# A change to a kernel

A Trainium2 kernel in raw Bass. Each change is traced through the code before it is run; then its result is given, and at the end why.

## The inputs

The reference program's inputs, by name, type and shape:

~~~text
x: float32 [3125, 256]
src: int32 [50000]
dst: int32 [50000]
L0_gnn_W: float32 [256, 256]
L0_gnn_att_src: float32 [8, 32]
L0_gnn_att_dst: float32 [8, 32]
L0_gnn_bias: float32 [256]
L0_gnn_gamma: float32 [256]
L0_gnn_beta: float32 [256]
L0_ffn_router_w: float32 [8, 256]
L0_ffn_w1: float32 [8, 682, 256]
L0_ffn_w2: float32 [8, 256, 682]
L0_ffn_w3: float32 [8, 682, 256]
L1_gnn_W: float32 [256, 256]
L1_gnn_b: float32 [256]
L1_ffn_W_fx: float32 [256, 512]
L1_ffn_b_fx: float32 [512]
L1_ffn_W_x: float32 [256, 512]
L1_ffn_b_x: float32 [512]
L1_ffn_W_slice: float32 [64, 64]
L1_ffn_b_slice: float32 [64]
L1_ffn_W_q: float32 [64, 64]
L1_ffn_W_k: float32 [64, 64]
L1_ffn_W_v: float32 [64, 64]
L1_ffn_W_out: float32 [512, 256]
L1_ffn_b_out: float32 [256]
L1_ffn_temperature: float32 [1, 8, 1, 1]
~~~

## The kernel

This version passes the check below. Parts that the changes do not touch are left out, as marked.

~~~python
from contextlib import ExitStack
import numpy as np
import concourse.bass as bass
from concourse import mybir
F32 = mybir.dt.float32
F32R = mybir.dt.float32r
I32 = mybir.dt.int32
U32 = mybir.dt.uint32
ALU = mybir.AluOpType
ACT = mybir.ActivationFunctionType
AX = mybir.AxisListType.X
N, C, E = 3125, 256, 50000
P, NT = 125, 25
TB = 5
H, D = 8, 32
EP = 128
ET = 392
SB = 14
NB = ET // SB
Q, J = 98, 4
XW = C + H
RW = C + 2 * H
NO_ROW = ET * EP
NO_CHAIN = ET
BIG = 3e38
EPS = 1e-5
class Steps:
    def __init__(self, sem):
        self.sem, self.n, self.turn = sem, 0, None
# ... lines 30 to 33 left out
    def loop(self, turn, k):
        self.turn, self.k, self.first = turn, k, self.n
    def end(self, turns):
        assert self.n - self.first == self.k, (self.n - self.first, self.k)
        self.n, self.turn = self.first + self.k * turns, None
class Kernel:
    def __init__(self, nc, ctx, out, arrays):
        self.nc, self.ctx, self.out, self.a = nc, ctx, out, arrays
        self.opened = None
        self.steps = {e: Steps(self.sem(f"{e}_steps")) for e in ("pe", "act", "dve", "pool")}
    def sb(self, name, shape, dt=F32, ctx=None):
        return (ctx or self.ctx).enter_context(self.nc.sbuf_tensor(name, shape, dt))
    def sem(self, name):
        s = self.nc.semaphore(name)
        if self.opened is None:
            return self.ctx.enter_context(s)
        self.opened.append(self.layer.enter_context(s))
        return self.opened[-1]
# ... lines 52 to 64 left out
        return self.nc.dram_tensor(name, shape, dt, kind=SCRATCH).ap()
SCRATCH = "Internal"
def setup(k):
# ... lines 68 to 73 stand in the diff
    k.rstd = k.sb("rstd", [P, NT])
    k.node = k.sb("node", [P, NT])
    k.deg = k.sb("deg", [P, NT])
    k.main_rows = k.sb("main_row", [128, NT], I32)
    k.chain_rows = k.sb("chain_row", [128, NT], I32)
    k.main_row, k.chain_row = k.main_rows[0:P, :], k.chain_rows[0:P, :]
    k.start_row = k.sb("start_row", [P, NT], I32)
    k.src_e = k.sb("src_e", [EP, ET], I32)
    k.dstq = k.sb("dstq", [Q, J * EP])
# ... lines 83 to 88 stand in the diff
    k.xh_tab = k.dram("xh_tab", [N, XW])
    k.adst_tab = k.dram("adst_tab", [N, H])
    k.adst_edge = k.dram("adst_edge", [ET * EP, H])
    k.gate = k.sb("gate", [P, 2, NT])
    k.places = k.sb("place", [128, 2, NT], I32)
# ... lines 94 to 97 left out
    k.dst_pad = k.dram("dst_pad", [ET * EP])
    k.start_tab = k.dram("start_tab", [N + 1])
    k.parts = k.dram("parts", [ET * EP + 1, RW])
    k.chains = k.dram("chains", [ET + 1, RW])
def tile_of(a, t):
    return a[:, bass.ds(t, 1), :].rearrange("p a c -> p (a c)")
def first_phase(k):
    nc, st = k.nc, k.steps
    ctx = ExitStack()
    with ctx:
        sb = lambda n, s, d=F32: k.sb(n, s, d, ctx)
# ... lines 109 to 114 stand in the diff
        before = sb("before", [P, NT])
        tile = sb("tile", [P, NT])
        tiles_i = sb("tile_i", [128, NT], I32)
# ... lines 118 to 120 left out
        start, end, last = sb("start", [P, NT]), sb("end", [P, NT]), sb("last", [P, NT])
        last_i, has, t0, t1 = sb("last_i", [P, NT], I32), sb("has", [P, NT]), sb("t0", [P, NT]), sb("t1", [P, NT])
# ... lines 123 to 125 left out
        w = sb("w", [128, 2, RW])
        att = sb("att", [128, 2, C])
        prod = sb("prod", [128, 2, C])
# ... lines 129 to 135 stand in the diff
        w_ready = k.sem("w_ready")
        xn_made, xt_turned, xt_made = k.sem("p_xn_made"), k.sem("p_xt_turned"), k.sem("p_xt_made")
# ... lines 138 to 142 left out
        consts = k.sem("consts")
        edges_f = k.sem("edges_f")
        pad_out = k.sem("pad_out")
        turned = k.sem("turned")
# ... lines 147 to 156 left out
        def _(sp):
            sp.wait_ge(padded, 2)
            for a, t in ((k.a["dst"], dstq_i), (k.a["src"], srcq_i)):
                sp.dma_start(t[0:full, :], a[0:full * J * EP].rearrange("(q e) -> q e", e=J * EP)).then_inc(edges_in, 16)
                sp.dma_start(t[full:full + 1, 0:rest], a[full * J * EP:E].rearrange("(q e) -> q e", q=1)).then_inc(edges_in, 16)
            sp.wait_ge(zeroed, 1)
# ... lines 163 to 165 left out
            sp.dma_start(k.dst_pad.rearrange("(q e) -> q e", q=Q), dstq[:, :]).then_inc(pad_out, 16)
            sp.wait_ge(starts_found, 1)
            sp.dma_start(k.start_tab[0:N].rearrange("(t p) -> t p", p=P), start_t[:, :]).then_inc(starts_out, 16)
            sp.dma_start(k.start_tab[N:N + 1].rearrange("(a b) -> a b", a=1), total[:, :]).then_inc(starts_out, 16)
            sp.wait_ge(starts_out, 32)
            sp.dma_start(end_t[:, :], k.start_tab[1:N + 1].rearrange("(t p) -> t p", p=P)).then_inc(ends_in, 16)
            sp.wait_ge(cleared, 16 * H)
            sp.wait_ge(out_done, 32)
        @block.scalar
        def _(act):
            act.dma_start(w[:, :, 0:C], k.a["L0_gnn_W"].rearrange("(a p) c -> p a c", p=128)).then_inc(w_in, 16)
            for i, name in enumerate(("L0_gnn_att_src", "L0_gnn_att_dst")):
                act.dma_start(att[:, i, :], k.a[name].rearrange("(a h) d -> a (h d)", a=1).to_broadcast([128, C])).then_inc(att_in, 16)
# ... lines 179 to 181 left out
            for i in range(NT // TB):
                for s in range(TB):
                    act.wait_ge(xt_turned, i * TB + s + 1 + TB)
                    act.wait_ge(projected, i * TB + s + 1)
                    nc.scalar.copy(xt[:, s, :, :].rearrange("p a n -> p (a n)"), k.ps[s % 3][:, 0:2 * P]).then_inc(xt_made, 1)
            act.wait_ge(taken, NT + TB)
            act.dma_start(k.xh_tab.rearrange("(t p) c -> p t c", p=P), k.xh[:, :, 0:XW]).then_inc(out_done, 16)
            act.dma_start(k.adst_tab.rearrange("(t p) c -> p t c", p=P), k.xh[:, :, XW:RW]).then_inc(out_done, 16)
        @block.gpsimd
        def _(pool):
            me = st["pool"]
# ... lines 193 to 199 stand in the diff
            nc.gpsimd.affine_select(out=k.ident[:, :], in_=k.ident[:, :], compare_op=ALU.not_equal, fill=1.0, base=0,
                                    pattern=[[-1, 128]], channel_multiplier=1)
            nc.gpsimd.iota(k.node[:, :], pattern=[[P, NT]], base=0, channel_multiplier=1,
                           allow_small_or_imprecise_dtypes=True).then_inc(consts, 1)
            pool.wait_ge(tiles_found, 1)
            pool.wait_ge(pad_out, 16)
            for t in range(NT):
                pool.indirect_dma_start(out=windows[:, t, :], out_offset=None, in_=k.dst_pad.rearrange("(a b) -> a b", b=EP),
                                        in_offset=bass.IndirectOffsetOnAxis(ap=tiles_i[:, t:t + 1], axis=0)).then_inc(windows_in, 16)
        @block.tensor
# ... lines 210 to 222 stand in the diff
            pe.wait_ge(w_ready, 1)
            pe.wait_ge(banks_read, 1)
# ... lines 225 to 239 left out
            nc.tensor.transpose(k.ps[0][0:NT, 0:P], start[:, :], k.ident[0:P, 0:P]).then_inc(starts_turned, 1)
            pe.wait_ge(ends_in, 16)
            nc.tensor.transpose(k.ps[1][0:P, 0:NT], end_t[:, :], k.ident[0:NT, 0:NT]).then_inc(ends_turned, 1)
        @block.vector
        def _(dve):
# ... lines 245 to 247 left out
            v.tensor_copy(dstq[:, :], dstq_i[:, :]).then_inc(edges_f, 1)
            dve.wait_ge(edges_f, 1)
            v.tensor_copy(srcq[:, :], srcq_i[:, :]).then_inc(edges_f, 1)
# ... lines 251 to 266 stand in the diff
            me(dve, v.tensor_tensor(k.joins[:, 1:ET], last_b[:, 1:ET], last_b[:, 0:ET - 1], ALU.is_equal))
            dve.wait_ge(consts, 1)
            for t in range(NT):
                v.tensor_scalar(trash[:, t, :], first_b[0:P, :], k.node[:, t:t + 1], None, ALU.is_lt, ALU.add, accum_out=before[:, t:t + 1])
            me(dve, v.memset(total[:, :], float(E)))
# ... lines 272 to 289 left out
            def take_body(i):
                for s in range(TB):
                    dve.wait_ge(projected, i * TB + s + 1 + TB)
                    v.tensor_scalar(tile_of(k.xh, i * TB + s), k.ps[3 + s][0:P, 0:RW], 1.0, None, ALU.mult).then_inc(taken, 1)
# ... lines 294 to 332 left out
    v, me = k.nc.vector, k.steps["dve"]
# ... lines 334 to 347 left out
def spread_phase(k):
    nc, st = k.nc, k.steps
    ctx = ExitStack()
    with ctx:
        sb = lambda n, s, d=F32: k.sb(n, s, d, ctx)
# ... lines 353 to 357 left out
        spread, turned, taken = k.sem("spread"), k.sem("s_turned"), k.sem("s_taken")
# ... lines 359 to 365 left out
        def _(pool):
# ... lines 367 to 369 left out
            for j in range(J):
                pool.indirect_dma_start(out=firsts[:, j, :], out_offset=None, in_=k.adst_tab,
                                        in_offset=bass.IndirectOffsetOnAxis(ap=k.tile_dst[:, j:j + 1], axis=0)).then_inc(firsts_in, 16)
            for t in range(SB):
                pool.indirect_dma_start(out=k.slots[0][0][:, t, :], out_offset=None, in_=k.xh_tab,
                                        in_offset=bass.IndirectOffsetOnAxis(ap=k.src_e[:, t:t + 1], axis=0)).then_inc(k.slots[0][1], 16)
        @block.tensor
        def _(pe):
            pe.wait_ge(spread, H)
            for h in range(H):
# ... lines 380 to 383 left out
                m.then_inc(turned, 1)
        @block.scalar
        def _(act):
            for h in range(H):
                act.wait_ge(turned, h + 1)
                nc.scalar.copy(k.adst_e[:, :, h].rearrange("p (q j) -> p j q", j=J), k.ps[h % 4][:, 0:ET].rearrange("p (j q) -> p j q", j=J)).then_inc(taken, 1)
        @block.vector
        def _(dve):
            v = nc.vector
            dve.wait_ge(sparse_in, 16)
            dve.wait_ge(firsts_in, 16 * J)
            st["dve"](dve, v.tensor_copy(sparse[:, :].rearrange("q (j m) -> q j m", j=J)[:, :, 0:H], firsts[:, :, :]))
            for h in range(H):
                v.tensor_tensor_scan(filled[:, h::H], k.cont_q[:, :], sparse[:, h::H], 0.0, ALU.mult, ALU.add).then_inc(spread, 1)
# ... lines 398 to 525 stand in the diff
                                         start=True, stop=True).then_inc(sums, 1)
        @block.scalar
        def _(act):
            act.sem_inc(taken, BK)
            act.sem_inc(weights_made, 1)
# ... lines 531 to 544 stand in the diff
IP = 2
PAIRS = ET // IP
ITEMS = PAIRS + NT - 1
IB = 7
ITURNS = -(-ITEMS // IB)
ISLOTS = ITURNS * IB
# ... lines 551 to 553 left out
RING = 8
GPAIRS = GB // IP
LAND = 4
class Walk:
    def __init__(self, k, ctx):
# ... lines 559 to 565 stand in the diff
    def scratch(self, ctx):
        sb = lambda n, s, d=F32: self.k.sb(f"walk_{n}", s, d, ctx)
        self.bound, self.pair_row, self.item_row = sb("bound", [NT - 1, 1]), sb("pair_row", [128, PAIRS]), sb("item_row", [128, ISLOTS])
        self.item_col, self.pair_col = sb("item_col", [IHALF, 2]), sb("pair_col", [Q, 2])
# ... lines 570 to 572 left out
        self.pick, self.pair_i = sb("pick", [Q, 2, ISLOTS]), sb("pair_i", [1, ISLOTS], I32)
    def on_pool(self, pool):
        g = self.k.nc.gpsimd
        iota = lambda out, pattern, base, by: g.iota(out, pattern=pattern, base=base, channel_multiplier=by, allow_small_or_imprecise_dtypes=True)
        iota(self.bound[:, :], [[0, 1]], P, P)
# ... lines 578 to 585 stand in the diff
        pe.wait_ge(self.reached, 1)
        t_.matmul(k.ps[1][:, 0:PAIRS], k.ones[0:NT - 1, :], self.past[:, :], start=True, stop=True).then_inc(self.summed, 1)
# ... lines 588 to 590 left out
        m.then_inc(self.spread, 1)
# ... lines 592 to 597 left out
    def on_vector(self, dve):
        k, v, me = self.k, self.k.nc.vector, self.k.steps["dve"]
        dve.wait_ge(self.consts, 1)
        dve.wait_ge(self.lasts, 1)
        v.tensor_scalar(self.past[:, :], k.ps[0][0:NT - 1, IP - 1:ET:IP], self.bound[:, 0:1], None, ALU.is_ge).then_inc(self.reached, 1)
# ... lines 603 to 629 left out
def sum_phase(k):
    nc, st = k.nc, k.steps
    ctx = ExitStack()
    w = k.walk
    with ctx:
        sb = lambda n, s, d=F32: k.sb(f"sum_{n}", s, d, ctx)
        sem = lambda n: k.sem(f"sum_{n}")
        rows = sb("rows", [EP, RING * GPAIRS, IP, C])
        hot = [sb(f"hot{s}", [EP, IB, IP, P]) for s in range(2)]
        rows_in = [k.gather_sem(f"sum_rows_in{s}") for s in range(RING)]
        landed, hot_made, sums, added, lanes = (sem(n) for n in ("landed", "hot_made", "sums", "added", "lanes"))
        lane = k.ps[IB][:, 0:P]
# ... lines 642 to 648 left out
        def _(pool):
            for b in range(GBATCHES):
                if b >= RING:
                    pool.wait_ge(sums, GPAIRS * (b - RING) + GPAIRS - 1 + NT)
                for t in range(GB):
                    at = b * GB + t
                    pool.indirect_dma_start(out=rows[:, at // IP % (RING * GPAIRS), at % IP, :], out_offset=None, in_=k.xn_tab,
                                            in_offset=bass.IndirectOffsetOnAxis(ap=k.src_e[:, at:at + 1], axis=0)).then_inc(rows_in[b % RING], 16)
        @block.tensor
        def _(pe):
            with pe.Fori(0, ITURNS // 2) as i:
                for u in range(2):
                    g = i * 2 + u
                    pe.wait_ge(hot_made, g + 1)
                    for s in range(IB):
                        n = g * IB + s
                        if s % LAND == 0:
                            last = n + min(LAND, IB - s) - 1
                            pe.wait_ge(landed, pe.value_load(w.batch[0:1, bass.ds(last, 1)], min_val=1, max_val=GBATCHES))
# ... lines 668 to 672 left out
                        m.then_inc(sums, 1)
        @block.vector
        def _(dve):
# ... lines 676 to 681 left out
            def add(g, u):
                for s in range(IB):
                    n = g * IB + s
                    node = dve.value_load(w.node[0:1, bass.ds(n, 1)], min_val=0, max_val=NT - 1)
                    dve.wait_ge(sums, n + 1)
# ... lines 687 to 693 stand in the diff
                mark(i * 2 + 1, 1)
                add(i * 2, 0)
# ... lines 696 to 699 left out
            add(ITURNS - 1, 1)
def gather_rows(pool, into, table, row, rows_in):
# ... lines 702 to 751 stand in the diff
            pe.wait_ge(lasts_in, 16)
            for c in range(2):
# ... lines 754 to 785 stand in the diff
            def lay(dst, bank, parts):
                me(dve, v.tensor_copy(dst[:, :].rearrange("p (q j) -> p j q", j=J), k.ps[bank][0:parts, 0:ET].rearrange("p (j q) -> p j q", j=J)))
# ... lines 788 to 821 stand in the diff
    ctx = ExitStack()
    BODIES = NT // TB
    with ctx:
        sb = lambda n, s, d=F32: k.sb(f"gn_{n}", s, d, ctx)
        sem = lambda n: k.sem(f"gn_{n}")
        main = k.mains
        chains = sb("chain", [128, NT, RW])
# ... lines 829 to 836 left out
        vecs_in, gaps, weights, weights_made, own_made, joined, summed, centred, squared, dev, root = (
            sem(n) for n in ("vecs_in", "gaps", "weights", "weights_made", "own_made", "joined", "summed", "centred", "squared", "dev", "root"))
# ... lines 839 to 841 left out
        def _(sp):
            for i, name in enumerate(("L0_gnn_bias", "L0_gnn_gamma", "L0_gnn_beta")):
                sp.dma_start(rowv[:, i, :], k.a[name].rearrange("(a c) -> a c", a=1).to_broadcast([P, C])).then_inc(vecs_in, 16)
# ... lines 845 to 929 left out
        self.made, self.turned, self.kept, self.multiplied, self.taken = (
            k.sem(f"{name}_{n}") for n in ("made", "turned", "kept", "multiplied", "taken"))
# ... lines 932 to 952 left out
    def on_vector(self, dve, fill, take, after=None):
# ... lines 954 to 975 left out
NE, HID = 8, 682
M = 128
NI = (2 * N + NE * (M - 1)) // M
# ... lines 979 to 981 left out
    nc, st = k.nc, k.steps
    ctx = ExitStack()
    with ctx:
        sb = lambda n, s, d=F32: k.sb(f"r_{n}", s, d, ctx)
        sem = lambda n: k.sem(f"r_{n}")
# ... lines 987 to 992 left out
        expert, item, lane = sb("expert", [P, NE]), sb("item", [P, NI]), sb("lane", [P, M])
# ... lines 994 to 997 left out
        before = sb("before", [P, P])
# ... lines 999 to 1128 left out
    ctx = ExitStack()
# ... lines 1130 to 1132 left out
        sb = lambda n, s, d=F32: k.sb(f"w{a}_{n}", s, d, ctx)
        sem = lambda n: k.sem(f"w{a}_{n}")
        raw = [[sb(f"raw{m}{s}", [128, 3, C] if m < 2 else [128, 2, HH]) for s in range(2)] for m in range(3)]
        come = [[sem(f"come{m}{s}") for s in range(2)] for m in range(3)]
        turned, high_made, low_made = sem("turned"), sem("high_made"), sem("low_made")
# ... lines 1138 to 1187 left out
def experts_phase(k, a):
    nc = k.nc
    ctx = ExitStack()
    HH = HB[a + 1] - HB[a]
    BLOCKS = [(b, min(128, HH - 128 * b)) for b in range(-(-HH // 128))]
    X = 4
    with ctx:
        sb = lambda n, s, d=F32: k.sb(f"e{a}_{n}", s, d, ctx)
        sem = lambda n: k.sem(f"e{a}_{n}")
        ix = [sb(f"ix{s}", [M, 1], I32) for s in range(X)]
# ... lines 1198 to 1206 left out
        ix_made, issuing, x_turned, x_high, x_kept = (sem(n) for n in ("ix_made", "issuing", "x_turned", "x_high", "x_kept"))
# ... lines 1208 to 1227 left out
            def load(i, s):
                sp.dma_start(y[s][:, :], rows[bass.ds(i, 1), :, :].rearrange("a p c -> (a p) c")).then_inc(y_in[s], 16)
            def store(i, s, turn):
                sp.wait_ge(y_kept, i + 3)
                sp.dma_start(rows[bass.ds(i, 1), :, :].rearrange("a p c -> (a p) c"), y[s][:, :]).then_inc(y_out[s], 16)
                sp.wait_ge(y_out[s], 16 * turn + 16)
# ... lines 1234 to 1412 left out
    nc, st = k.nc, k.steps
    ctx = ExitStack()
    GROUPS = NT // TB
    with ctx:
        sb = lambda n, s, d=F32: k.sb(f"c_{n}", s, d, ctx)
        sem = lambda n: k.sem(f"c_{n}")
# ... lines 1419 to 1479 left out
HD = 64
# ... lines 1481 to 1483 left out
    nc, st = k.nc, k.steps
    ctx = ExitStack()
    with ctx:
        sb = lambda n, s, d=F32: k.sb(f"n_{n}", s, d, ctx)
        sem = lambda n: k.sem(f"n_{n}")
# ... lines 1489 to 1581 left out
def attention_phase(k):
    nc, st = k.nc, k.steps
    ctx = ExitStack()
    with ctx:
        sb = lambda n, s, d=F32: k.sb(f"t_{n}", s, d, ctx)
        sem = lambda n: k.sem(f"t_{n}")
# ... lines 1588 to 1591 left out
        logit = sb("logit", [P, TB, H, HD])
# ... lines 1593 to 1601 left out
        made, turned, kept, logits, biased, peaked, less, exped, summed, weighed, w_turned, w_kept, added = (
            sem(n) for n in ("made", "turned", "kept", "logits", "biased", "peaked", "less", "exped", "summed", "weighed", "w_turned", "w_kept", "added"))
        mid, mid_pe, mid_act = sem("mid"), sem("mid_pe"), sem("mid_act")
        result, joined, stored = sem("result"), sem("joined"), sem("stored")
        block = ctx.enter_context(nc.Block())
        T, L, X, U = k.ps[0], (k.ps[1], k.ps[2]), k.ps[3], k.ps[4:8]
# ... lines 1608 to 1754 left out
        def _(dve):
# ... lines 1756 to 1806 left out
            for d in range(2):
                rows = slice(64 * d, 64 * d + 64)
# ... lines 1809 to 1815 left out
            for d in range(2):
                rows = slice(64 * d, 64 * d + 64)
# ... lines 1818 to 1831 left out
def build(nc, out, **arrays):
    ctx = ExitStack()
    with ctx:
# ... lines 1835 to 1837 left out
        with ExitStack() as gat:
            k.adst_e = k.sb("adst_e", [EP, ET, H], F32, gat)
            k.slots = rows_slots(k, "gat", XW, range(1), gat)
            with ExitStack() as projecting:
                k.xh = k.sb("xh", [P, NT, RW], F32, projecting)
# ... lines 1843 to 1854 stand in the diff
        router_phase(k)
        with ExitStack() as moe:
# ... lines 1857 to 1893 left out
~~~

## The check

Each version is built for the chip and then run in the instruction-level simulator with its race detector on. The run must end, and the outputs must be finite and agree with the reference within bounds. A version can fail by a data race, a semaphore race, a deadlock, NaN or inf, wrong values, a read of memory that it has not written, or a refusal by the build. The simulator fills memory that was never written with NaN and refuses most reads of bytes that still belong to an earlier tile.

## Change 1, to the kernel above

~~~diff
--- before.py
+++ after.py
@@ -68,6 +68,7 @@
     k.ps = [k.ctx.enter_context(k.nc.psum_tensor(f"bank{i}", [128, 512], F32)) for i in range(8)]
     k.ident = k.sb("ident", [128, 128])
     k.ones = k.sb("ones", [128, 128])
+    k.lane = k.sb("lane", [128, EP])
     k.res = k.sb("res", [P, NT, C])
     k.stats = k.sb("stats", [P, NT, 6])
     k.mv = k.sb("mv", [P, NT, 2])
@@ -83,6 +84,7 @@
     k.dst_e = k.sb("dst_e", [EP, ET])
     k.fwd_e = k.sb("fwd_e", [EP, ET])
     k.bwd_e = k.sb("bwd_e", [EP, ET])
+    k.seat_e = k.sb("seat_e", [EP, ET])
     k.joins = k.sb("joins", [128, ET])
     k.cont_q = k.sb("cont_q", [Q, J * EP])
     k.tile_dst = k.sb("tile_dst", [Q, J], I32)
@@ -109,6 +111,7 @@
         srcq_i, dstq_i = sb("srcq_i", [Q, J * EP], I32), sb("dstq_i", [Q, J * EP], I32)
         srcq, dstq = sb("srcq", [Q, J * EP]), k.dstq
         same = sb("same", [Q, J * EP + 1])
+        seat, seat0, minus = sb("seat", [Q, J * EP]), sb("seat0", [Q, J * EP]), sb("minus", [Q, J * EP])
         first_b = sb("first_b", [128, ET])
         last_b = sb("last_b", [128, ET])
         trash = sb("trash", [P, NT, ET])
@@ -129,7 +132,7 @@
         xn = sb("xn", [P, TB, C])
         xt = sb("xt", [128, TB, 2, P])
         zeros = sb("zeros", [Q, J * EP])
-        zeroed, cleared = k.sem("zeroed"), k.sem("cleared")
+        zeroed, cleared, placed = k.sem("zeroed"), k.sem("cleared"), k.sem("placed")
         mark = sb("mark", [1, 1])
         w_in, att_in = k.sem("w_in"), k.sem("att_in")
         deviations, roots = k.sem("p_deviations"), k.sem("p_roots")
@@ -193,7 +196,9 @@
             nc.gpsimd.memset(srcq_i[:, :], 0).then_inc(padded, 1)
             nc.gpsimd.memset(dstq_i[:, :], N).then_inc(padded, 1)
             nc.gpsimd.memset(zeros[:, :], 0.0).then_inc(zeroed, 1)
+            nc.gpsimd.iota(minus[:, :], pattern=[[0, J], [-1, EP]], base=0, channel_multiplier=0, allow_small_or_imprecise_dtypes=True).then_inc(placed, 1)
             nc.gpsimd.memset(k.ones[:, :], 1.0)
+            nc.gpsimd.iota(k.lane[:, :], pattern=[[1, EP]], base=0, channel_multiplier=0, allow_small_or_imprecise_dtypes=True)
             for rows in (tiles_i[:, :], k.main_rows[:, :], k.chain_rows[:, :], k.places[:, :, :]):
                 nc.gpsimd.memset(rows, 0)
             me(pool, nc.gpsimd.memset(k.ident[:, :], 0.0))
@@ -210,13 +215,13 @@
         def _(pe):
             pe.wait_ge(edges_f, 4)
             pe.wait_ge(consts, 1)
-            for b, t in enumerate((dstq, srcq, same, same)):
+            for b, t in enumerate((dstq, srcq, same, same, seat)):
                 for j in range(J):
                     at = j * EP + (b == 3)
                     last_mm = nc.tensor.transpose(k.ps[b][:, j * Q:(j + 1) * Q], t[:, at:at + EP], k.ident[0:Q, 0:Q])
                 last_mm.then_inc(turned, 1)
             pe.wait_ge(ends_b, 1)
-            nc.tensor.matmul(k.ps[4][:, 0:ET], k.ident[:, 0:1].to_broadcast([128, 128]), k.dst_e[:, :], start=True, stop=True).then_inc(turned, 1)
+            nc.tensor.matmul(k.ps[6][:, 0:ET], k.ident[:, 0:1].to_broadcast([128, 128]), k.dst_e[:, :], start=True, stop=True).then_inc(turned, 1)
             nc.tensor.matmul(k.ps[5][:, 0:ET], k.ident[:, EP - 1:EP].to_broadcast([128, 128]), k.dst_e[:, :], start=True, stop=True).then_inc(turned, 1)
             pe.sem_inc(xt_turned, TB)
             pe.sem_inc(projected, TB)
@@ -251,16 +256,19 @@
             me(dve, v.tensor_tensor(same[:, 1:J * EP], dstq[:, 1:J * EP], dstq[:, 0:J * EP - 1], ALU.is_equal))
             me(dve, v.memset(same[:, 0:J * EP + 1:EP], 0.0))
             v.tensor_copy(k.cont_q[:, :], same[:, 0:J * EP])
-            me(dve, v.tensor_scalar(k.tile_dst[:, :], dstq[:, 0:J * EP:EP], float(N - 1), None, ALU.min))
+            v.tensor_scalar(k.tile_dst[:, :], dstq[:, 0:J * EP:EP], float(N - 1), None, ALU.min)
+            dve.wait_ge(placed, 1)
+            me(dve, v.scalar_tensor_tensor(out=seat0[:, :], in0=same[:, 1:J * EP + 1], scalar=-1.0, in1=minus[:, :], op0=ALU.add, op1=ALU.mult))
+            me(dve, v.tensor_tensor_scan(seat[:, ::-1], same[:, 1:J * EP + 1][:, ::-1], seat0[:, ::-1], 0.0, ALU.mult, ALU.add))
             v.tensor_scalar(same[:, :], same[:, :], -1.0, BIG, ALU.add, ALU.mult).then_inc(edges_f, 2)
-            for b, t in enumerate((k.dst_e, k.src_e, k.fwd_e, k.bwd_e)):
+            for b, t in enumerate((k.dst_e, k.src_e, k.fwd_e, k.bwd_e, k.seat_e)):
                 dve.wait_ge(turned, b + 1)
                 me(dve, v.tensor_copy(t[:, :].rearrange("p (q j) -> p j q", j=J),
                                       k.ps[b][:, 0:ET].rearrange("p (j q) -> p j q", j=J)))
                 if b == 0:
                     dve.sem_inc(ends_b, 1)
-            dve.wait_ge(turned, 6)
-            v.tensor_copy(first_b[:, :], k.ps[4][:, 0:ET])
+            dve.wait_ge(turned, 7)
+            v.tensor_copy(first_b[:, :], k.ps[6][:, 0:ET])
             me(dve, v.tensor_copy(last_b[:, :], k.ps[5][:, 0:ET]))
             dve.sem_inc(banks_read, 1)
             me(dve, v.memset(k.joins[:, 0:1], 0.0))
@@ -398,128 +406,99 @@
 R = 4
 def rows_slots(k, name, width, slots, ctx):
     return [(k.sb(f"{name}_rows{s}", [EP, SB, width], F32, ctx), k.gather_sem(f"{name}_rows_in{s}")) for s in slots]
-def edge_phase(k, name, table, weighted, here):
+def edge_phase(k):
     nc, st = k.nc, k.steps
     ctx = ExitStack()
-    sums_w = C + H if weighted else C
-    out_w = RW if weighted else C
+    sums_w = C + H
     BK = 7
     rows, rows_in = zip(*k.slots)
     with ctx:
-        sb = lambda n, s, d=F32: k.sb(f"{name}_{n}", s, d, ctx)
-        sem = lambda n: k.sem(f"{name}_{n}")
-        ix = [sb(f"ix{s}", [EP, SB], I32) for s in range(R)]
-        dstb = [sb(f"dstb{s}", [EP, SB * EP]) for s in range(2)]
+        sb = lambda n, s, d=F32: k.sb(f"gat_{n}", s, d, ctx)
+        sem = lambda n: k.sem(f"gat_{n}")
         same = [sb(f"same{s}", [EP, SB, EP]) for s in range(2)]
-        outs = [sb(f"outs{s}", [EP, SB, out_w]) for s in range(2)]
-        if weighted:
-            logit0, logit, shifted = (sb(n, [EP, SB, H]) for n in ("logit0", "logit", "shifted"))
-            mask8 = sb("mask8", [EP, 2, SB, H])
-            masks = sb("masks", [SB * H, 2 * EP])
-            running, maxima = sb("running", [SB * H, EP]), sb("maxima", [SB * H, EP])
-        outs_free = sem("outs_free")
-        ix_made, issuing = sem("ix_made"), sem("issuing")
-        dstb_in = [sem(f"dstb_in{s}") for s in range(2)]
-        outs_out = [sem(f"outs_out{s}") for s in range(2)]
-        same_made, logits_made, logits_turned, masks_in = sem("same_made"), sem("logits_made"), sem("logits_turned"), sem("masks_in")
+        outs = [sb(f"outs{s}", [EP, SB, RW]) for s in range(2)]
+        logit0, logit, shifted = (sb(n, [EP, SB, H]) for n in ("logit0", "logit", "shifted"))
+        mask8 = sb("mask8", [EP, 2, SB, H])
+        masks = sb("masks", [SB * H, 2 * EP])
+        maxima = sb("maxima", [SB * H, EP])
+        outs_free, lanes, outs_out = sem("outs_free"), sem("lanes"), [sem(f"outs_out{s}") for s in range(2)]
+        same_made, mask_made, masks_turned, masks_in = sem("same_made"), sem("mask_made"), sem("masks_turned"), sem("masks_in")
+        logits_made, logits_turned = sem("logits_made"), sem("logits_turned")
         maxima_made, maxima_turned, maxima_in, less_max = sem("maxima_made"), sem("maxima_turned"), sem("maxima_in"), sem("less_max")
         weights_made, messages, sums, taken = sem("weights_made"), sem("messages"), sem("sums"), sem("taken")
         block = ctx.enter_context(nc.Block())
+        turned_logit, turned_mask = k.ps[0][0:SB * H, 0:EP], k.ps[0][0:SB * H, 0:2 * EP]
+        running, weight = k.ps[0][0:SB * H, EP:2 * EP], k.ps[0][:, EP:EP + SB * H]
+        turned_max, lane = k.ps[0][:, 2 * EP:2 * EP + SB * H], k.ps[0][:, 3 * EP:4 * EP]
         @block.sync
         def _(sp):
-            out_rows = k.parts[0:ET * EP, 0:out_w].rearrange("(b t e) c -> e b t c", t=SB, e=EP)
-            dst_rows = k.dst_pad.rearrange("(b e) -> b e", b=NB)
+            out_rows = k.parts[0:ET * EP, :].rearrange("(b t e) c -> b e t c", t=SB, e=EP)
             sp.sem_inc(outs_free, 2)
-            def load(b, s, guarded=True):
-                if guarded:
-                    sp.wait_ge(same_made, b)
-                sp.dma_start(dstb[s][:, :], dst_rows[bass.ds(b, 1), :].to_broadcast([EP, SB * EP])).then_inc(dstb_in[s], 16)
-            def store(b, s, turn):
+            for b in range(NB):
+                s = b % 2
                 sp.wait_ge(taken, b * SB + SB + BK)
-                if weighted:
-                    sp.wait_ge(maxima_in, b + 1)
-                sp.dma_start(out_rows[:, bass.ds(b, 1), :, :].rearrange("e b t c -> e (b t) c"), outs[s][:, :, :]).then_inc(outs_out[s], 16)
-                sp.wait_ge(outs_out[s], 16 * turn + 16)
+                sp.wait_ge(maxima_in, b + 1)
+                sp.dma_start(out_rows[b], outs[s][:, :, :]).then_inc(outs_out[s], 16)
+                sp.wait_ge(outs_out[s], 16 * (b // 2) + 16)
                 sp.sem_inc(outs_free, 1)
-            load(0, 0, guarded=False)
-            with sp.Fori(0, NB // 2 - 1) as i:
-                load(i * 2 + 1, 1)
-                store(i * 2, 0, i)
-                load(i * 2 + 2, 0)
-                store(i * 2 + 1, 1, i)
-            load(NB - 1, 1)
-            store(NB - 2, 0, NB // 2 - 1)
-            store(NB - 1, 1, NB // 2 - 1)
         @block.gpsimd
         def _(pool):
-            def gather(b, s):
-                pool.wait_ge(sums, b * SB + SB)
-                nc.gpsimd.tensor_copy(ix[s][:, :], k.src_e[:, bass.ds(b * SB, SB)]).then_inc(ix_made, 1)
-                pool.wait_ge(ix_made, b + 1 - here)
-                pool.sem_inc(issuing, 1)
+            for b in range(1, NB):
+                if b >= R:
+                    pool.wait_ge(sums, b * SB + SB)
                 for t in range(SB):
-                    pool.indirect_dma_start(out=rows[s][:, t, :], out_offset=None, in_=table,
-                                            in_offset=bass.IndirectOffsetOnAxis(ap=ix[s][:, t:t + 1], axis=0)).then_inc(rows_in[s], 16)
-            for s in range(here, R):
-                gather(s, s)
-            with pool.Fori(1, NB // R) as i:
-                for s in range(R):
-                    gather(i * R + s, s)
+                    pool.indirect_dma_start(out=rows[b % R][:, t, :], out_offset=None, in_=k.xh_tab,
+                                            in_offset=bass.IndirectOffsetOnAxis(ap=k.src_e[:, b * SB + t:b * SB + t + 1], axis=0)).then_inc(rows_in[b % R], 16)
         @block.vector
         def _(dve):
             v, me = nc.vector, st["dve"]
-            dve.sem_inc(same_made, 1)
+            me(dve, v.tensor_copy(lane, k.lane[:, :]))
             with dve.Fori(0, NB // R) as i:
-                if weighted:
-                    me.loop(i, 2 * R)
+                me.loop(i, R)
                 for s in range(R):
                     b = i * R + s
-                    dve.wait_ge(dstb_in[s % 2], 16 * (R // 2) * i + 16 * (s // 2) + 16)
                     dve.wait_ge(sums, b * SB + SB * (R - 1))
-                    v.tensor_tensor(same[s % 2][:, :, :], dstb[s % 2][:, :].rearrange("p (t e) -> p t e", t=SB),
-                                    k.dst_e[:, bass.ds(b * SB, SB)].rearrange("p (t a) -> p t a", a=1).to_broadcast([EP, SB, EP]),
+                    v.tensor_tensor(same[s % 2][:, :, :], lane.rearrange("p (t e) -> p t e", t=1).to_broadcast([EP, SB, EP]),
+                                    k.seat_e[:, bass.ds(b * SB, SB)].rearrange("p (t a) -> p t a", a=1).to_broadcast([EP, SB, EP]),
                                     ALU.is_equal).then_inc(same_made, 1)
-                    if not weighted:
-                        continue
                     for m, mask in enumerate((k.fwd_e, k.bwd_e)):
-                        v.tensor_scalar(mask8[:, m, :, :], mask[:, bass.ds(b * SB, SB)].rearrange("p (t a) -> p t a", a=1).to_broadcast([EP, SB, H]),
-                                        1.0, None, ALU.mult)
+                        last = v.tensor_scalar(mask8[:, m, :, :], mask[:, bass.ds(b * SB, SB)].rearrange("p (t a) -> p t a", a=1).to_broadcast([EP, SB, H]),
+                                               1.0, None, ALU.mult)
+                    last.then_inc(mask_made, 1)
                     dve.wait_ge(rows_in[s], 16 * SB * i + 16 * SB)
                     me(dve, v.tensor_tensor(logit0[:, :, :], rows[s][:, :, C:C + H], k.adst_e[:, bass.ds(b * SB, SB), :], ALU.add))
                     v.scalar_tensor_tensor(out=logit[:, :, :], in0=logit0[:, :, :], scalar=0.2, in1=logit0[:, :, :], op0=ALU.mult, op1=ALU.max).then_inc(logits_made, 1)
-                    dve.wait_ge(masks_in, b + 1)
-                    me(dve, v.tensor_tensor_scan(running[:, :], masks[:, 0:EP], k.ps[0][0:SB * H, 0:EP], -BIG, ALU.add, ALU.max))
+                    dve.wait_ge(logits_turned, b + 1)
+                    v.tensor_tensor_scan(running, masks[:, 0:EP], turned_logit, -BIG, ALU.add, ALU.max).then_inc(lanes, 1)
+                    dve.wait_ge(lanes, b + 1)
                     v.tensor_tensor_scan(maxima[:, ::-1], masks[:, EP:2 * EP][:, ::-1], running[:, ::-1], -BIG, ALU.add, ALU.max).then_inc(maxima_made, 1)
                     dve.wait_ge(maxima_in, b + 1)
-                    v.tensor_tensor(shifted[:, :, :], logit[:, :, :], outs[s % 2][:, :, C + H:RW], ALU.subtract).then_inc(less_max, 1)
+                    v.tensor_tensor(shifted[:, :, :], logit[:, :, :], turned_max.rearrange("p (t h) -> p t h", h=H), ALU.subtract).then_inc(less_max, 1)
                     dve.wait_ge(weights_made, b + 2)
                     for half in range(2):
                         t0, t1 = half * SB // 2, (half + 1) * SB // 2
                         f = rows[s][:, t0:t1, 0:C].rearrange("p t (h d) -> p t h d", h=H)
-                        v.tensor_tensor(f, f, rows[s][:, t0:t1, C:C + H].rearrange("p t (h a) -> p t h a", a=1).to_broadcast([EP, SB // 2, H, D]),
+                        v.tensor_tensor(f, f, weight[:, t0 * H:t1 * H].rearrange("p (t h a) -> p t h a", h=H, a=1).to_broadcast([EP, SB // 2, H, D]),
                                         ALU.mult).then_inc(messages, 1)
-                if weighted:
-                    me.end(NB // R)
+                me.end(NB // R)
         @block.tensor
         def _(pe):
             pe.sem_inc(sums, R * SB)
             with pe.Fori(0, NB // R) as i:
                 for s in range(R):
                     b = i * R + s
-                    if weighted:
-                        pe.wait_ge(logits_made, b + 1)
-                        pe.wait_ge(weights_made, b + 1)
-                        nc.tensor.transpose(k.ps[0][0:SB * H, 0:EP], logit[:, :, :].rearrange("p t h -> p (t h)"), k.ident[:, :])
-                        for m in range(2):
-                            mm = nc.tensor.transpose(k.ps[0][0:SB * H, EP * (m + 1):EP * (m + 2)], mask8[:, m, :, :].rearrange("p t h -> p (t h)"), k.ident[:, :])
-                        mm.then_inc(logits_turned, 1)
-                        pe.wait_ge(maxima_made, b + 1)
-                        nc.tensor.transpose(k.ps[0][:, 384:384 + SB * H], maxima[:, :], k.ident[0:SB * H, 0:SB * H]).then_inc(maxima_turned, 1)
-                    pe.wait_ge(same_made, b + 2)
-                    if not weighted:
-                        pe.wait_ge(rows_in[s], 16 * SB * i + 16 * SB)
+                    pe.wait_ge(mask_made, b + 1)
+                    for m in range(2):
+                        mm = nc.tensor.transpose(turned_mask[:, EP * m:EP * (m + 1)], mask8[:, m, :, :].rearrange("p t h -> p (t h)"), k.ident[:, :])
+                    mm.then_inc(masks_turned, 1)
+                    pe.wait_ge(masks_in, b + 1)
+                    pe.wait_ge(logits_made, b + 1)
+                    nc.tensor.transpose(turned_logit, logit[:, :, :].rearrange("p t h -> p (t h)"), k.ident[:, :]).then_inc(logits_turned, 1)
+                    pe.wait_ge(maxima_made, b + 1)
+                    nc.tensor.transpose(turned_max, maxima[:, :], k.ident[0:SB * H, 0:SB * H]).then_inc(maxima_turned, 1)
+                    pe.wait_ge(same_made, b + 1)
                     for t in range(SB):
-                        if weighted and t % (SB // 2) == 0:
+                        if t % (SB // 2) == 0:
                             pe.wait_ge(messages, 2 * b + 1 + 2 * t // SB)
                         pe.wait_ge(taken, b * SB + t + 1)
                         nc.tensor.matmul(k.ps[1 + t % BK][:, 0:sums_w], same[s % 2][:, t, :], rows[s][:, t, 0:sums_w],
@@ -531,14 +510,14 @@
             with act.Fori(0, NB // R) as i:
                 for s in range(R):
                     b = i * R + s
+                    act.wait_ge(masks_turned, b + 1)
+                    nc.scalar.copy(masks[:, :], turned_mask).then_inc(masks_in, 1)
                     act.wait_ge(outs_free, b + 1)
-                    if weighted:
-                        act.wait_ge(logits_turned, b + 1)
-                        nc.scalar.copy(masks[:, :], k.ps[0][0:SB * H, EP:3 * EP]).then_inc(masks_in, 1)
-                        act.wait_ge(maxima_turned, b + 1)
-                        nc.scalar.copy(outs[s % 2][:, :, C + H:RW], k.ps[0][:, 384:384 + SB * H].rearrange("p (t h) -> p t h", h=H)).then_inc(maxima_in, 1)
-                        act.wait_ge(less_max, b + 1)
-                        nc.scalar.activation(rows[s][:, :, C:C + H], shifted[:, :, :], ACT.Exp).then_inc(weights_made, 1)
+                    act.wait_ge(maxima_turned, b + 1)
+                    nc.scalar.copy(outs[s % 2][:, :, C + H:RW], turned_max.rearrange("p (t h) -> p t h", h=H)).then_inc(maxima_in, 1)
+                    act.wait_ge(less_max, b + 1)
+                    nc.scalar.activation(rows[s][:, :, C:C + H], shifted[:, :, :], ACT.Exp)
+                    nc.scalar.activation(weight, shifted[:, :, :].rearrange("p t h -> p (t h)"), ACT.Exp).then_inc(weights_made, 1)
                     for t in range(SB):
                         act.wait_ge(sums, b * SB + t + 1 + R * SB)
                         nc.scalar.copy(outs[s % 2][:, t, 0:sums_w], k.ps[1 + t % BK][:, 0:sums_w]).then_inc(taken, 1)
@@ -559,7 +538,7 @@
         self.k = k
         sb = lambda n, s, d=F32: k.sb(f"walk_{n}", s, d, ctx)
         sem = lambda n: k.sem(f"walk_{n}")
-        self.lane, self.local = sb("lane", [128, P]), sb("local", [128, ISLOTS, IP])
+        self.local = sb("local", [128, ISLOTS, IP])
         self.slot, self.node, self.batch = sb("slot", [1, ISLOTS], I32), sb("node", [1, ISLOTS], I32), sb("batch", [1, ISLOTS], I32)
         self.consts, self.lasts, self.reached, self.summed, self.found, self.spread, self.picked, self.laid = (
             sem(n) for n in ("consts", "lasts", "reached", "summed", "found", "spread", "picked", "laid"))
@@ -578,8 +557,7 @@
         iota(self.pair_row[:, :], [[1, PAIRS]], 0, 0)
         iota(self.item_row[:, :], [[1, ISLOTS]], 0, 0)
         iota(self.item_col[:, :], [[IHALF, 2]], 0, 1)
-        iota(self.pair_col[:, :], [[1, 2]], 0, 2)
-        iota(self.lane[:, :], [[1, P]], 0, 0).then_inc(self.consts, 1)
+        iota(self.pair_col[:, :], [[1, 2]], 0, 2).then_inc(self.consts, 1)
     def on_tensor(self, pe):
         k, t_ = self.k, self.k.nc.tensor
         t_.matmul(k.ps[0][:, 0:ET], k.ident[:, EP - 1:EP].to_broadcast([128, 128]), k.dst_e[:, :], start=True, stop=True).then_inc(self.lasts, 1)
@@ -687,7 +665,7 @@
                     dve.wait_ge(added, n + IB - 1)
                     into = tile_of(k.sums[(u * IB + s) % 2], node)
                     v.tensor_tensor(into, into, k.ps[s][0:P, 0:C], ALU.add).then_inc(added, 1)
-            v.tensor_copy(lane, w.lane[:, :]).then_inc(lanes, 1)
+            v.tensor_copy(lane, k.lane[:, 0:P]).then_inc(lanes, 1)
             dve.wait_ge(lanes, 1)
             mark(0, 0)
             with dve.Fori(0, ITURNS // 2 - 1) as i:
@@ -702,50 +680,46 @@
     for t in range(NT):
         pool.indirect_dma_start(out=into[:, t, :], out_offset=None, in_=table,
                                 in_offset=bass.IndirectOffsetOnAxis(ap=row[:, t:t + 1], axis=0)).then_inc(rows_in, 16)
-def chain_phase(k, name, weighted):
+def chain_phase(k):
     nc, st = k.nc, k.steps
     ctx = ExitStack()
-    w = RW if weighted else C
+    w = RW
     with ctx:
-        sb = lambda n, s, d=F32: k.sb(f"{name}c_{n}", s, d, ctx)
-        sem = lambda n: k.sem(f"{name}c_{n}")
+        sb = lambda n, s, d=F32: k.sb(f"chain_{n}", s, d, ctx)
+        sem = lambda n: k.sem(f"chain_{n}")
         lasts, carried = sb("lasts", [Q, J, w]), sb("carried", [Q, J, w])
         last_t = [sb(f"last_t{c}", [128, ET]) for c in range(2)]
         sum_t = [sb(f"sum_t{c}", [128, ET]) for c in range(2)]
         dummy = sb("dummy", [1, RW])
-        if weighted:
-            den_t, max_t, den_c, max_c, neg, keep, scale = (sb(n, [H, ET]) for n in ("den_t", "max_t", "den_c", "max_c", "neg", "keep", "scale"))
-            sel = sb("sel", [H, C])
+        den_t, max_t, den_c, max_c, neg, keep, scale = (sb(n, [H, ET]) for n in ("den_t", "max_t", "den_c", "max_c", "neg", "keep", "scale"))
+        sel = sb("sel", [H, C])
         lasts_in, dummies, sel_made, turned = sem("lasts_in"), sem("dummies"), sem("sel_made"), sem("turned")
         dummies_out = sem("dummies_out")
         drops, factors, spread, scanned, back, rows_made, stored = (sem(n) for n in ("drops", "factors", "spread", "scanned", "back", "rows_made", "stored"))
         block = ctx.enter_context(nc.Block())
         @block.sync
         def _(sp):
-            if weighted:
-                sp.wait_ge(dummies, 1)
-                sp.dma_start(k.parts[NO_ROW:NO_ROW + 1, :], dummy[:, :]).then_inc(dummies_out, 16)
-                sp.dma_start(k.chains[NO_CHAIN:NO_CHAIN + 1, :], dummy[:, :]).then_inc(dummies_out, 16)
+            sp.wait_ge(dummies, 1)
+            sp.dma_start(k.parts[NO_ROW:NO_ROW + 1, :], dummy[:, :]).then_inc(dummies_out, 16)
+            sp.dma_start(k.chains[NO_CHAIN:NO_CHAIN + 1, :], dummy[:, :]).then_inc(dummies_out, 16)
             sp.dma_start(lasts[:, :, :], k.parts[0:ET * EP, :].rearrange("(q j e) c -> q j e c", q=Q, j=J)[:, :, EP - 1, 0:w]).then_inc(lasts_in, 16)
-            if weighted:
-                sp.dma_start(k.xh[:, :, 0:XW], k.xh_tab.rearrange("(t p) c -> p t c", p=P)).then_inc(stored, 16)
-                sp.dma_start(k.xh[:, :, XW:RW], k.adst_tab.rearrange("(t p) c -> p t c", p=P)).then_inc(stored, 16)
+            sp.dma_start(k.xh[:, :, 0:XW], k.xh_tab.rearrange("(t p) c -> p t c", p=P)).then_inc(stored, 16)
+            sp.dma_start(k.xh[:, :, XW:RW], k.adst_tab.rearrange("(t p) c -> p t c", p=P)).then_inc(stored, 16)
             sp.wait_ge(rows_made, 1)
             sp.dma_start(k.chains[0:ET, 0:w].rearrange("(q j) c -> q j c", j=J), carried[:, :, :]).then_inc(stored, 16)
-            sp.wait_ge(stored, 48 if weighted else 16)
+            sp.wait_ge(stored, 48)
         @block.gpsimd
         def _(pool):
-            if weighted:
-                me = st["pool"]
-                nc.gpsimd.memset(dummy[:, 0:C + H], 0.0)
-                me(pool, nc.gpsimd.memset(dummy[:, C + H:RW], -BIG))
-                pool.sem_inc(dummies, 1)
-                me(pool, nc.gpsimd.memset(sel[:, :], 1.0))
-                me(pool, nc.gpsimd.affine_select(out=sel[:, :], in_=sel[:, :], compare_op=ALU.is_ge, fill=0.0, base=0,
-                                                 pattern=[[1, C]], channel_multiplier=-D))
-                nc.gpsimd.affine_select(out=sel[:, :], in_=sel[:, :], compare_op=ALU.is_ge, fill=0.0, base=D - 1,
-                                        pattern=[[-1, C]], channel_multiplier=D).then_inc(sel_made, 1)
-                pool.wait_ge(dummies_out, 32)
+            me = st["pool"]
+            nc.gpsimd.memset(dummy[:, 0:C + H], 0.0)
+            me(pool, nc.gpsimd.memset(dummy[:, C + H:RW], -BIG))
+            pool.sem_inc(dummies, 1)
+            me(pool, nc.gpsimd.memset(sel[:, :], 1.0))
+            me(pool, nc.gpsimd.affine_select(out=sel[:, :], in_=sel[:, :], compare_op=ALU.is_ge, fill=0.0, base=0,
+                                             pattern=[[1, C]], channel_multiplier=-D))
+            nc.gpsimd.affine_select(out=sel[:, :], in_=sel[:, :], compare_op=ALU.is_ge, fill=0.0, base=D - 1,
+                                    pattern=[[-1, C]], channel_multiplier=D).then_inc(sel_made, 1)
+            pool.wait_ge(dummies_out, 32)
             gather_rows(pool, k.mains_all, k.parts[:, :], k.main_rows, k.mains_in)
         @block.tensor
         def _(pe):
@@ -754,32 +728,29 @@
                 for j in range(J):
                     m = nc.tensor.transpose(k.ps[c][:, j * Q:(j + 1) * Q], lasts[:, j, c * 128:(c + 1) * 128], k.ident[0:Q, 0:Q])
                 m.then_inc(turned, 1)
-            if weighted:
-                for c in range(2):
-                    for j in range(J):
-                        m = nc.tensor.transpose(k.ps[2 + c][0:H, j * Q:(j + 1) * Q], lasts[:, j, C + c * H:C + (c + 1) * H], k.ident[0:Q, 0:Q])
-                    m.then_inc(turned, 1)
-                pe.wait_ge(sel_made, 1)
-                pe.wait_ge(factors, 3)
-                for c in range(2):
-                    nc.tensor.matmul(k.ps[4 + c][:, 0:ET], sel[:, c * 128:(c + 1) * 128], keep[:, :], start=True, stop=True)
-                    nc.tensor.matmul(k.ps[6 + c][:, 0:ET], sel[:, c * 128:(c + 1) * 128], scale[:, :], start=True, stop=True).then_inc(spread, 1)
-            pe.wait_ge(scanned, 3 if weighted else 2)
+            for c in range(2):
+                for j in range(J):
+                    m = nc.tensor.transpose(k.ps[2 + c][0:H, j * Q:(j + 1) * Q], lasts[:, j, C + c * H:C + (c + 1) * H], k.ident[0:Q, 0:Q])
+                m.then_inc(turned, 1)
+            pe.wait_ge(sel_made, 1)
+            pe.wait_ge(factors, 3)
+            for c in range(2):
+                nc.tensor.matmul(k.ps[4 + c][:, 0:ET], sel[:, c * 128:(c + 1) * 128], keep[:, :], start=True, stop=True)
+                nc.tensor.matmul(k.ps[6 + c][:, 0:ET], sel[:, c * 128:(c + 1) * 128], scale[:, :], start=True, stop=True).then_inc(spread, 1)
+            pe.wait_ge(scanned, 3)
             for c in range(2):
                 for j in range(J):
                     m = nc.tensor.transpose(k.ps[c][0:Q, j * 128:(j + 1) * 128], sum_t[c][:, j:ET:J], k.ident[:, :])
                 m.then_inc(back, 1)
-            if weighted:
-                for c, t in enumerate((den_c, max_c)):
-                    for j in range(J):
-                        m = nc.tensor.transpose(k.ps[2 + c][0:Q, j * H:(j + 1) * H], t[:, j:ET:J], k.ident[0:H, 0:H])
-                    m.then_inc(back, 1)
+            for c, t in enumerate((den_c, max_c)):
+                for j in range(J):
+                    m = nc.tensor.transpose(k.ps[2 + c][0:Q, j * H:(j + 1) * H], t[:, j:ET:J], k.ident[0:H, 0:H])
+                m.then_inc(back, 1)
         @block.scalar
         def _(act):
-            if weighted:
-                act.wait_ge(drops, 1)
-                nc.scalar.activation(keep[:, :], keep[:, :], ACT.Exp).then_inc(factors, 1)
-                nc.scalar.activation(scale[:, :], scale[:, :], ACT.Exp).then_inc(factors, 1)
+            act.wait_ge(drops, 1)
+            nc.scalar.activation(keep[:, :], keep[:, :], ACT.Exp).then_inc(factors, 1)
+            nc.scalar.activation(scale[:, :], scale[:, :], ACT.Exp).then_inc(factors, 1)
         @block.vector
         def _(dve):
             v, me = nc.vector, st["dve"]
@@ -788,34 +759,29 @@
             for c in range(2):
                 dve.wait_ge(turned, c + 1)
                 lay(last_t[c], c, 128)
-            if weighted:
-                dve.wait_ge(turned, 4)
-                lay(den_t, 2, H)
-                lay(max_t, 3, H)
-                me(dve, v.tensor_scalar(neg[:, :], k.joins[0:H, :], -1.0, BIG, ALU.add, ALU.mult))
-                me(dve, v.tensor_tensor_scan(max_c[:, :], neg[:, :], max_t[:, :], -BIG, ALU.add, ALU.max))
-                v.memset(keep[:, 0:1], 0.0)
-                me(dve, v.tensor_tensor(keep[:, 1:ET], max_c[:, 0:ET - 1], max_c[:, 1:ET], ALU.subtract))
-                me(dve, v.tensor_tensor(keep[:, :], keep[:, :], k.joins[0:H, :], ALU.mult))
-                v.tensor_tensor(scale[:, :], max_t[:, :], max_c[:, :], ALU.subtract).then_inc(drops, 1)
-                dve.wait_ge(factors, 2)
-                v.tensor_tensor(keep[:, :], keep[:, :], k.joins[0:H, :], ALU.mult).then_inc(factors, 1)
-                me(dve, v.tensor_tensor(den_t[:, :], den_t[:, :], scale[:, :], ALU.mult))
-                v.tensor_tensor_scan(den_c[:, :], keep[:, :], den_t[:, :], 0.0, ALU.mult, ALU.add).then_inc(scanned, 1)
-                for c in range(2):
-                    dve.wait_ge(spread, c + 1)
-                    me(dve, v.tensor_tensor(last_t[c][:, :], last_t[c][:, :], k.ps[6 + c][:, 0:ET], ALU.mult))
-                    v.tensor_tensor_scan(sum_t[c][:, :], k.ps[4 + c][:, 0:ET], last_t[c][:, :], 0.0, ALU.mult, ALU.add).then_inc(scanned, 1)
-            else:
-                for c in range(2):
-                    v.tensor_tensor_scan(sum_t[c][:, :], k.joins[:, :], last_t[c][:, :], 0.0, ALU.mult, ALU.add).then_inc(scanned, 1)
+            dve.wait_ge(turned, 4)
+            lay(den_t, 2, H)
+            lay(max_t, 3, H)
+            me(dve, v.tensor_scalar(neg[:, :], k.joins[0:H, :], -1.0, BIG, ALU.add, ALU.mult))
+            me(dve, v.tensor_tensor_scan(max_c[:, :], neg[:, :], max_t[:, :], -BIG, ALU.add, ALU.max))
+            v.memset(keep[:, 0:1], 0.0)
+            me(dve, v.tensor_tensor(keep[:, 1:ET], max_c[:, 0:ET - 1], max_c[:, 1:ET], ALU.subtract))
+            me(dve, v.tensor_tensor(keep[:, :], keep[:, :], k.joins[0:H, :], ALU.mult))
+            v.tensor_tensor(scale[:, :], max_t[:, :], max_c[:, :], ALU.subtract).then_inc(drops, 1)
+            dve.wait_ge(factors, 2)
+            v.tensor_tensor(keep[:, :], keep[:, :], k.joins[0:H, :], ALU.mult).then_inc(factors, 1)
+            me(dve, v.tensor_tensor(den_t[:, :], den_t[:, :], scale[:, :], ALU.mult))
+            v.tensor_tensor_scan(den_c[:, :], keep[:, :], den_t[:, :], 0.0, ALU.mult, ALU.add).then_inc(scanned, 1)
+            for c in range(2):
+                dve.wait_ge(spread, c + 1)
+                me(dve, v.tensor_tensor(last_t[c][:, :], last_t[c][:, :], k.ps[6 + c][:, 0:ET], ALU.mult))
+                v.tensor_tensor_scan(sum_t[c][:, :], k.ps[4 + c][:, 0:ET], last_t[c][:, :], 0.0, ALU.mult, ALU.add).then_inc(scanned, 1)
             for c in range(2):
                 dve.wait_ge(back, c + 1)
                 me(dve, v.tensor_copy(carried[:, :, c * 128:(c + 1) * 128], k.ps[c][0:Q, :].rearrange("p (j c) -> p j c", j=J)))
-            if weighted:
-                for c in range(2):
-                    dve.wait_ge(back, c + 3)
-                    me(dve, v.tensor_copy(carried[:, :, C + c * H:C + (c + 1) * H], k.ps[2 + c][0:Q, 0:J * H].rearrange("p (j h) -> p j h", j=J)))
+            for c in range(2):
+                dve.wait_ge(back, c + 3)
+                me(dve, v.tensor_copy(carried[:, :, C + c * H:C + (c + 1) * H], k.ps[2 + c][0:Q, 0:J * H].rearrange("p (j h) -> p j h", j=J)))
             dve.sem_inc(rows_made, 1)
 def gat_node_phase(k):
     nc, st = k.nc, k.steps
@@ -1843,12 +1809,12 @@
                 first_phase(k)
                 spread_phase(k)
             k.slots += rows_slots(k, "gat", XW, range(1, R), gat)
-            edge_phase(k, "gat", k.xh_tab, True, here=1)
+            edge_phase(k)
         with ExitStack() as gat:
             k.xh = k.sb("xh_back", [P, NT, RW], F32, gat)
             k.mains_all, k.mains_in = k.sb("gat_mains", [128, NT, RW], F32, gat), k.gather_sem("gat_mains_in")
             k.mains = k.mains_all[0:P, :, :]
-            chain_phase(k, "gat", True)
+            chain_phase(k)
             gat_node_phase(k)
         k.close_layer()
         k.open_layer()
~~~

### Trace

1. The hunks, in order.
 - `setup`: new `k.lane` [128,128] and `k.seat_e` [128,392].
 - First phase scratch: `seat`, `seat0`, `minus` [98,512], and semaphore `placed`.
 - Pool: iota into `minus` (inc `placed`) and into `k.lane`.
 - PE: a fifth transpose group into bank 4; the first-edge broadcast moves from bank 4 to bank 6.
 - DVE: `seat0`, `seat`, a fifth copy, wait `turned` 7, `first_b` from bank 6.
 - `edge_phase`: unweighted form, `ix`, `dstb`, `issuing` gone; gathers and stores unrolled; bank 0 re-laid; new semaphores `lanes`, `mask_made`, `masks_turned`.
 - ACT: masks copied first, a second Exp into PSUM.
 - `Walk`: `self.lane` gone, `consts` rides on `pair_col`; `sum_phase` reads `k.lane[:, 0:P]`.
 - `chain_phase`: weighted branch only; `build` calls follow.

2. Seat arithmetic. `same[j]` is 1 where edge j continues edge j-1, and 0 at 0,128,...,512. `seat0[j] = (same[j+1]-1) * minus[j]`, with `minus[j] = -(j%128)`. At j=127, same[128]=0 gives (-1)(-127)=127. Inside a run it gives 0. The reversed scan is `state = same[j+1]*state + seat0[j]`, so a run at 3..5 yields 5, 5, 5. The seat is the run's last position within its tile. Index 512 is written by the stepped memset, which is waited through `me` before the read.

3. Order in the first phase. `minus` is waited by `placed` 1. `seat0` and `seat` each pass through `me`, so the in-place rewrite of `same` comes after both reads. That rewrite raises `edges_f` from 2 to 4, and PE waits 4; `seat` was already waited by then. `tile_dst` loses its `me`, but its printed reader is the later spread phase. Closed.

4. Banks and `turned`. PE incs 1..5 for banks 0..4, then waits `ends_b`, then incs 6 (bank 6) and 7 (bank 5). DVE copies bank b at `turned` b+1, emits `ends_b` after b=0, and so never blocks PE. `first_b` and `last_b` wait 7. Projections later use banks 3..7; PE waits `banks_read`, sent after banks 4, 6 and 5 were read. All five groups use 98-column pieces, 392 of 512. Closed.

5. Does the new selector give the sums that later readers take? Old: every row of a run received the run's sum. New: `same[p, e'] = (e' == seat[p])`, and the matmul gives row e' the sum over p, so only the run's last row is filled and others get 0. `chain_phase` reads `EP - 1`, row 127 of each tile, which is the last row of its run. The other reader is the gather by `k.main_rows`, whose computing lines are left out. A forward chain needs the node's piece in its final tile, and first-phase buffers named `last`, `last_i` fit the last edge, but this stays open.

6. Bank 0 map in columns: masks 0..255; logits 0..127; `running` 128..255; `weight` 128..239; `turned_max` 256..367; `lane` 384..511. Total is 512 fp32, one bank. Can two engines meet here? The Trainium skill's PSUM page says two engines in one bank and quadrant collide even at different columns, so each access matters.

7. Trip b=0. DVE writes `lane`, waits by `me`, then reads it for `same`, then makes two masks; the last raises `mask_made` to 1. The VectorE queue is strict FIFO, so `same` has left bank 0 first. PE waits 1 and transposes masks; `masks_turned` 1. ACT copies; `masks_in` 1. Meanwhile DVE's `logit0` and `logit` touch SBUF only. PE waits `masks_in` and `logits_made`, writes `turned_logit`; `logits_turned` 1. ACT is then waiting on `maxima_turned`. DVE scans logits into `running`, `lanes` 1, waits 1, scans back to `maxima`. PE waits `maxima_made`, writes `turned_max`. ACT copies it; `maxima_in` 1. DVE subtracts; `less_max` 1. ACT does Exp into `rows`, Exp into `weight`; `weights_made` reaches 2. DVE waits b+2=2 and multiplies. PE's matmuls are in banks 1..7.

8. Turnover into b=1. DVE reads `lane` for `same` after its messages. PE may enter the next mask transposes only at `mask_made` 2, after DVE's `weight` and `lane` reads. ACT reaches bank 0 again only at `masks_turned` 2. At b=27 nothing differs. Every bank 0 handoff has a wait. Could transposes destroy `lane`? First-write flags clear bits, not data, per the PSUM page; columns 384..511 are never outputs. Closed.

9. SBUF reuse. `masks` for b+1 is written by ACT after `masks_turned` b+2, behind both scans of b in DVE order. `mask8`, `logit` and `maxima` were consumed by PE before `maxima_in`, which DVE waited. `shifted` is free because DVE waited `weights_made`. `masks` reaches the scan through `masks_in`, PE, `logits_turned`. `same` slot: DVE waits `sums` 14b+42 against an initial 56, meaning matmuls through b-2 are done; two slots suffice. `same_made` lost its seed and PE's wait fell from b+2 to b+1. Consistent.

10. Gathers. For b=4 the wait is `sums` 70 = 56+14, batch 0 finished; for b=27 it is 392 = 56+336, batch 23 finished. Slot 0's first batch comes from `spread_phase`, so the loop starts at 1. `rows_in[s]` targets 224(i+1), and a slot is reissued only after its earlier target was used, so no mixed counts. Static slices of `k.src_e` need no `ix`.

11. Stores. `taken` starts at 7; store b waits 14b+21, plus `maxima_in` b+1. `outs_free` starts at 2, ACT waits b+1, so batch b needs the store of b-2. `out_rows[b]` is [128,14,272], matching `outs`. 28*14*128 = 50176 rows. PE's `taken` wait n+1 with n=14b+t frees bank 1+t%7. No cycle appears.

12. Step counter: `me.loop(i, R)` and only `logit0` uses `me` inside; 4 per turn matches the assert. The `lane` copy precedes the loop.

13. Legality. Each DVE operation has one PSUM tensor input: `lane` with `seat_e`, masks with logits or `running`, `logit` with `turned_max`, `f` with `weight`. PSUM writes are fp32. Pool touches only SBUF. `k.lane` is made in the first phase and read phases later; 125 of its columns match P. `Walk.consts` is raised after every iota, on the last one. Other uses of `self.lane` would lie in omitted lines.

14. `chain_phase` keeps the old weighted statements and counts: `stored` 48, `scanned` 3, `factors` 3. In space, the edge phase drops two 7168-byte `dstb` buffers; the first phase gains 6144 bytes plus 2080 persistent. Totals cannot be formed.

15. Nothing printed fails. The riskiest access is DVE reading `lane` and `weight` in bank 0 beside PE and ACT; `pe.wait_ge(mask_made, b + 1)` closes it. The remaining doubts are the hidden `main_row` choice and space. The forecast is a pass.

Verdict before the run: it passes the check (chance of passing: 83 in 100).

### Result

The version passed the check. It also gave the right result on a Trainium2 chip.

## Why change 1 passed

A near version failed with a data race:

~~~text
RaceCondition: Single-core race (core 0)
WRITE(gat_rows0) without proper synchronization with prior op READ(gat_rows0) which is PE instruction #161, but this WRITE is only synchronized with PE instructions through #156. The current op is SDMA packets on SWDGE queue 0 (qPoolDynamic) engines 0,1,2,3,4,5,6,7,8,9,10,11,12,13,14,15 (#110 on engine 0).
Prior Instruction I-2580 :  PE Matmult wait:S[gat_taken]>=R[PE_tmp_2577] out=[dt.float32@bank1_set:[[512, 128], [1, 264]]] in=[dt.float32@gat_rows0_set:[[3696, 128], [1, 264]], dt.float32@gat_same0_set:[[1792, 128], [1, 128]]] start_tensor_calc=True stop_tensor_calc=True tile_size=(128, 128) tile_position=(0, 0)  update:S[gat_sums]++1
[cut]
~~~

From that version to this one:

~~~diff
--- before.py
+++ after.py
@@ -446,5 +446,5 @@
             for b in range(1, NB):
                 if b >= R:
-                    pool.wait_ge(sums, (b - R) * SB + SB)
+                    pool.wait_ge(sums, b * SB + SB)
                 for t in range(SB):
                     pool.indirect_dma_start(out=rows[b % R][:, t, :], out_offset=None, in_=k.xh_tab,
~~~

The wait most easily got wrong is the unrolled gather's `pool.wait_ge(sums, b * SB + SB)`. `sums` starts with a credit: `pe.sem_inc(sums, R * SB)` adds 56 before any matmul. Refilling slot `b % R` is safe once batch b-4 has been multiplied, so the target is 56 + 14(b-4) + 14 = 14b + 14, which is the printed line.

The near version wrote `(b - R) * SB + SB`, which leaves the credit out of the target. For b = 4 to 7 its targets are 14, 28, 42 and 56, all met by the seed alone. For b = 8 it asks 70, which shows only batch 0 done, where batch 4 (126) is needed. The message fits: a `qPoolDynamic` write to `gat_rows0` is ordered after PE only through #156, while PE #161, a matmul fed from `gat_rows0` and `gat_same0`, still reads it. The write is likely the b = 4 gather; the message does not name the batch.

Bank 0 is the other close place. PE, ACT and DVE pass it through `mask_made`, `masks_turned`, `masks_in`, `logits_turned`, `maxima_made`, `maxima_turned`, `maxima_in`, `less_max` and `weights_made`, so no two are in it at once. The bank rule is from the Trainium skill's PSUM page; the deciding count rule comes from the code.

The trace in hindsight. The forecast was right. Step 10 decided it: it counted the seed into the target, "`sums` 70 = 56+14" at b = 4 and 392 = 56+336 at b = 27, and both recount correctly (336 is 24 batches, 0 to 23). That is the line the near version broke, although step 15 called bank 0 the riskiest access; steps 6 to 8 close that too. Step 5 left the rows gathered by `k.main_rows` open and step 14 left space open; both rested on left-out lines, and the pass settles that the build fits and the values agree. Step 13's remark on other uses of `self.lane` is settled likewise.

To carry over. When a gather loop is unrolled and its wait rewritten, recompute each target from the semaphore's seed plus all the increments through the batch that last used the slot; a target at or below the seed guards nothing.
